# A change to a kernel

A Trainium2 kernel in raw Bass. Each change is traced through the code before it is run; then its result is given, and at the end why.

## The inputs

From the reference program:

~~~python
kernel_name = 'mk_adj_ffn_d2_adj_r2_0c82df'
~~~

The reference program's inputs, by name, type and shape:

~~~text
x: float32 [8, 1024, 128]
adj: int32 [8, 1024, 1024]
L0_gnn_W: float32 [256, 128]
L0_gnn_b: float32 [128]
L0_ffn_Wg: float32 [128, 8]
L0_ffn_bg: float32 [8]
L0_ffn_W1: float32 [8, 128, 512]
L0_ffn_b1: float32 [8, 512]
L0_ffn_W2: float32 [8, 512, 128]
L0_ffn_b2: float32 [8, 128]
L1_gnn_Wq: float32 [128, 128]
L1_gnn_Wk: float32 [128, 128]
L1_gnn_Wv: float32 [128, 128]
L1_gnn_Wo: float32 [128, 128]
L1_gnn_bo: float32 [128]
L1_ffn_router_w1: float32 [128, 64]
L1_ffn_router_b1: float32 [64]
L1_ffn_router_w2: float32 [64, 6]
L1_ffn_router_b2: float32 [6]
L1_ffn_expert_w1: float32 [6, 128, 128]
L1_ffn_expert_b1: float32 [6, 128]
L1_ffn_expert_w2: float32 [6, 128, 128]
L1_ffn_expert_b2: float32 [6, 128]
L1_ffn_expert_w3: float32 [6, 128, 128]
L1_ffn_expert_b3: float32 [6, 128]
~~~

## The kernel

This version passes the check below. Parts that the changes do not touch are left out, as marked.

~~~python
from contextlib import ExitStack
import concourse.bass as bass
from concourse import mybir
F32 = mybir.dt.float32
BF16 = mybir.dt.bfloat16
F16 = mybir.dt.float16
U8 = mybir.dt.uint8
I32 = mybir.dt.int32
U32 = mybir.dt.uint32
ALU = mybir.AluOpType
ACT = mybir.ActivationFunctionType
AX = mybir.AxisListType
GRAPHS, NODES, C = 8, 1024, 128
P = 128
TILES = NODES // P
HALF = 512
HTILES = HALF // P
SLOTS = 25
TOP = 32
ROUNDS = TOP // 8
ROWS = NODES + 1
E0, HID0 = 8, 512
HC = HID0 // P
E1, RH = 6, 64
EP = 8
HEADS, D = 8, 16
PARTS = 3
PAIRS = 6
QPART = [0, 1, 0, 1, 2, 0]
KPART = [0, 0, 1, 1, 0, 2]
SROWS = PAIRS * D
GH = 4
BIG = float(2 ** 30)
LOWEST = -3.0e38
EPS = 1e-5
ORDER0 = [(hf, e) for hf in range(2) for e in range(E0)]
FINDS_EARLY = 12
ORDER1 = [(hf, e) for hf in range(2) for e in range(E1)]
AHEAD = 2
UNITS_LATE = 4
def spread(main, extra):
    s, done = [], 0
    for n, step in enumerate(main):
        s.append(step)
        upto = (n + 1) * len(extra) // len(main)
        s += extra[done:upto]
        done = upto
    return s + extra[done:]
def schedule(att, unit, near, load):
# ... lines 50 to 52 left out
            scores.append(("mask", t))
            if t + 1 < TILES:
                scores.append(("load_mask", t + 1))
            scores += [("s", t, h) for h in range(HEADS)]
    finds = []
    if near:
        for t in range(AHEAD, TILES):
            finds += [("find", t, 0), ("find", t, 1)]
            if t + 2 < TILES:
                finds.insert(len(finds) - 1, ("load_adj", t + 2))
            finds.append(("pmax", t - AHEAD))
        finds += [("pmax", t) for t in range(TILES - AHEAD, TILES - 1)]
    def experts0(mine):
        s = []
        for k in range(len(mine) + 1):
            if k < len(mine):
                s += [("up0", mine[k], c) for c in range(HC)]
            if k > 0:
                s += [("down0", mine[k - 1], tt) for tt in range(HTILES)] + [("acc0", mine[k - 1])]
        return s
# ... lines 73 to 134 left out
    chain = []
# ... lines 136 to 146 left out
        chain += [("t0",)]
    if load:
        chain += [("next_adj", 0), ("next_adj", 1)]
    if unit:
        chain += [("v",), ("next_mask",)]
    if load:
        chain += [("load_x",), ("find", 0, 0)]
    if near:
        chain += [("cha", 0)]
    if load:
        chain += [("find", 0, 1)]
    if near:
        chain += [("chb", 0), ("chc", 0)]
    if load:
        chain += [("lnv", 0), ("ln", 0), ("store_x",), ("find", 1, 0), ("find", 1, 1)]
    experts1 = []
    if att:
        n1 = len(ORDER1)
        for k in range(n1 + 3):
            if k < n1:
                experts1.append(("u1", k))
# ... lines 168 to 179 left out
def signals(step):
    k = step[0]
    H = lambda *key: [("H", key, 1)]
    Y = lambda *key: [("Y", key, 1)]
# ... lines 184 to 200 left out
        return [(f"adj{step[1] % 2}", step, 16)]
    if k in ("load_mask", "next_mask"):
        return [("adjm", step, 16)]
    if k == "mask":
        return [("adjmf", step, 1)]
    if k == "find":
        return [("adjf", step, 1)] if step[2] == 0 else [("idx", step, 1)]
    if k == "pmax":
        return [(f"gat{step[1] % 2}", step, 16 * SLOTS), ("gf", step, 1), ("aggr", step, 1)]
    if k == "qT":
        return H("ta", 0) + H("ta", 1) + H("tq", 0) + H("tq", 1)
    if k == "qk":
        i = step[1]
        return (H("qk", i, 0) + H("qk", i, 1) + [("q1", ("q1", i, 0), 1), ("q1", ("q1", i, 1), 1),
                ("parts", step, 1), ("pd", step, 16), ("stack", step, 16 * PAIRS)])
# ... lines 216 to 252 left out
BANKS = {"A": 2, "H": 2, "Y": 2}
# ... lines 254 to 260 left out
        for step in self.steps:
# ... lines 262 to 274 left out
    def after(self, times):
        if times > 1:
            assert all((self.ring[n] - self.start["ring"].get(n, 0)) % BANKS[n] == 0 for n in self.ring)
        end = {n: self.start.get(n, 0) + times * c for n, c in self.count.items()}
        return {**self.start, **end, "ring": self.ring}
def graph_kernel(nc, x, adj, gW, gb, Wg, bg, W1, b1, W2, b2, Wq, Wk, Wv, Wo, bo,
                 rw1, rb1, rw2, rb2, ew1, eb1, ew2, eb2, ew3, eb3, out):
    ctx = ExitStack()
    with ctx:
        def sb(name, shape, dt=F32):
            return ctx.enter_context(nc.sbuf_tensor(name, shape, dt))
        def sem(name):
            return ctx.enter_context(nc.semaphore(name))
        table = nc.dram_tensor("table", (ROWS, C), F32, kind="Internal").ap()
        parts_dram = nc.dram_tensor("parts_dram", (2, PARTS, P, NODES), BF16, kind="Internal").ap()
# ... lines 290 to 302 left out
        EB1, EB2, RB1 = E0 * HC, E0 * HC + E1, E0 * HC + 2 * E1
        bias_diag = sb("bias_diag", [2 * TILES * EP, HTILES, C])
        ident = sb("ident", [P, P])
        identb = sb("identb", [P, P], BF16)
        countdown = sb("countdown", [P, NODES], F16)
        eidx = sb("eidx", [P, TILES, EP])
        pool_pad = sb("pool_pad", [1, 4])
        dve_pad = sb("dve_pad", [1, 4])
        xn0 = sb("xn0", [P, TILES, C])
        adj_sb = sb("adj_sb", [P, 2, NODES], I32)
        score = sb("score", [P, NODES], F16)
        top = sb("top", [P, 2, TOP])
        slot_idx = sb("slot_idx", [P, TILES, SLOTS], U32)
        floor = sb("floor", [P, TILES])
        keeps = [sb(f"keep{i}", [P, TILES]) for i in range(3)]
        G = sb("G", [P, 2, SLOTS, C])
        agg = sb("agg", [P, TILES, C])
        res_b = sb("res_b", [P, TILES, C])
        res_n = sb("res_n", [P, TILES, C])
        xn = sb("xn", [P, TILES, C])
        XT = sb("XT", [P, NODES])
        XT2 = sb("XT2", [P, NODES])
        XB = sb("XB", [P, NODES])
# ... lines 326 to 342 left out
        WT = sb("WT", [2 * TILES * EP, P])
# ... lines 344 to 346 left out
        HB = sb("HB", [P, 2, HC, HALF])
# ... lines 348 to 350 left out
        QS = sb("QS", [P, HEADS, NODES], BF16)
        KS = sb("KS", [P, HEADS, NODES], BF16)
        VS = sb("VS", [P, TILES, HEADS * (D + 1) + 32 - (D + 1)])
        VH = VS[:, :, 0:HEADS * (D + 1)].rearrange("p t (h e) -> p t h e", e=D + 1)
        parts = sb("parts", [P, PARTS, NODES], BF16)
        junk = parts[:, 0, :]
        MX = sb("MX", [P, HEADS, TILES])
# ... lines 358 to 363 left out
        XF = mask[:, 0:2, :].rearrange("p a n -> p (a n)").bitcast(F32)
        XQ = HB[:, 1, 0:2, :].rearrange("p a (t c) -> p (a t) c", c=C)
        rest = tmp
        CT = tmp
        ctxn = xn[:, 0:HTILES, :]
        ring_banks = {
            "A": [ctx.enter_context(nc.psum_tensor(f"PA{i}", [P, NODES], F32)) for i in range(2)],
            "H": [ctx.enter_context(nc.psum_tensor(f"PH{i}", [P, HALF], F32)) for i in range(2)],
            "Y": [ctx.enter_context(nc.psum_tensor(f"PY{i}", [P, HALF], F32)) for i in range(2)],
        }
        full = {f"{n}{i}": sem(f"psum_{n}{i}_full") for n, r in ring_banks.items() for i in range(len(r))}
        free = {f"{n}{i}": sem(f"psum_{n}{i}_free") for n, r in ring_banks.items() for i in range(len(r))}
        s_w = sem("weights_loaded")
        s_const = sem("constants_made")
        s_ident = sem("identity_zeroed")
        s_btp = sem("bias_transposed")
        s_bt = sem("bias_columns_copied")
        S = {name: sem(words) for name, words in {
            "var": "variance_ready", "sq": "deviation_ready", "xn0": "normed_input_ready",
            "xn": "normed_ready", "x1": "gnn_done", "xin": "x_loaded",
            "took": "residual_taken", "resx": "residual_loaded", "tab": "table_stored",
            "adj0": "adjacency_loaded0", "adj1": "adjacency_loaded1", "adjf": "adjacency_used",
            "adjm": "mask_adjacency_loaded", "adjmf": "mask_adjacency_used",
            "idx": "slot_indices_ready", "gat0": "neighbours_fetched0", "gat1": "neighbours_fetched1",
            "gf": "neighbours_used", "aggr": "aggregate_ready", "q1": "first_part_ready",
            "parts": "parts_ready", "pd": "parts_stored", "stack": "stacks_loaded",
            "dl": "router_input_ready", "ed": "router_exp_ready", "wts": "expert_weights_ready",
            "mp": "max_parts_ready", "ms": "max_rows_stacked", "out": "stored"}.items()}
        state = {n: 1 for n in free} | {"out": 16, "ring": {}}
        passes = []
        for g in range(-3, GRAPHS):
# ... lines 395 to 400 left out
        def over_passes(eng, body):
            for g, ps in passes:
                if g == 0:
                    with eng.Fori(0, GRAPHS - 3) as b:
                        body(ps, b, b)
                else:
                    body(ps, 0, g)
        def reached(ps, turn, name, key=None):
            here = ps.place[name, key] if key is not None else 0
            return turn * ps.count.get(name, 0) + (ps.start.get(name, 0) + here)
        def at(ps, turn, name, key=None):
            return S[name], reached(ps, turn, name, key)
        def psum(ps, key):
            return ring_banks[ps.bank[key][0]][int(ps.bank[key][1])]
        def ring_place(ps, turn, key):
            name = ps.bank[key]
            return name, turn * ps.count[name] + (ps.start[name] + ps.place["bank", key])
        def is_free(ps, turn, key):
            name, v = ring_place(ps, turn, key)
            return free[name], v - 1
        def is_taken(ps, turn, key):
            name, v = ring_place(ps, turn, key)
            return free[name], v
        def is_full(ps, turn, key):
            name, v = ring_place(ps, turn, key)
            return full[name], v - 1
        def filled(ps, key):
            return full[ps.bank[key]], 1
        def emptied(ps, key):
            return free[ps.bank[key]], 1
# ... lines 431 to 437 left out
        def held_by(eng, pad, pool=False):
            if pool:
                eng.tensor_tensor(pad[0:1, 0:1], pad[0:1, 1:2], pad[0:1, 2:3], ALU.add)
                eng.drain()
            else:
                eng.memset(pad[0:1, 0:1], 0.0)
# ... lines 444 to 463 left out
        N_LOADS = 16 * (len(loads) + len(late_loads))
        N_CONST = 6
        @block.sync
        def _(sp):
            sp.wait_ge(s_const, N_CONST)
            sp.dma_start(table[NODES:ROWS, :], zrows).then_inc(S["out"], 16)
            def body(ps, turn, b):
                for step in ps.steps:
                    kind = step[0]
                    if kind == "load_x":
                        if ps.near:
                            sp.wait_ge(*is_taken(ps, turn, ("xn", 1)))
                        sp.dma_start(xn0[:, :, :], x_v[b + 3, :, :, :]).then_inc(S["xin"], 16)
                    elif kind == "load_w":
                        for dst, src in loads + late_loads:
                            sp.dma_start(dst, src).then_inc(s_w, 16)
                    elif kind == "load_res":
                        if ps.unit:
                            sp.wait_ge(*at(ps, turn, "took", ("take",)))
                        sp.dma_start(res_n[:, :, :], x_v[b + 2, :, :, :]).then_inc(S["resx"], 16)
                    elif kind == "store_x":
                        sp.wait_ge(*at(ps, turn, "xn0", ("ln", 0)))
                        sp.dma_start(table[0:NODES, :].rearrange("(t p) c -> p t c", p=P),
                                     xn0[:, :, :]).then_inc(S["tab"], 16)
                    elif kind == "load_adj":
                        t = step[1]
                        sp.wait_ge(*at(ps, turn, "adjf", ("find", t - 2, 0) if t - 2 >= AHEAD else None))
                        sp.dma_start(adj_sb[:, t % 2, :], adj_v[b + 2, t, :, :]).then_inc(S[f"adj{t % 2}"], 16)
                    elif kind == "next_adj":
                        t = step[1]
                        if ps.near:
                            sp.wait_ge(*at(ps, turn, "adjf", ("find", TILES - 2 + t, 0)))
                        sp.dma_start(adj_sb[:, t, :], adj_v[b + 3, t, :, :]).then_inc(S[f"adj{t}"], 16)
                    elif kind == "load_mask":
                        t = step[1]
                        sp.wait_ge(*at(ps, turn, "adjmf", ("mask", t - 1)))
                        sp.dma_start(adjm[:, :], adj_v[b, t, :, :]).then_inc(S["adjm"], 16)
                    elif kind == "next_mask":
                        if ps.att:
                            sp.wait_ge(*at(ps, turn, "adjmf", ("mask", TILES - 1)))
                        sp.dma_start(adjm[:, :], adj_v[b + 1, 0, :, :]).then_inc(S["adjm"], 16)
                    elif kind == "qk":
                        i = step[1]
                        sp.wait_ge(*at(ps, turn, "parts", step))
                        sp.dma_start(parts_dram[i, :, :, :].rearrange("k p n -> p k n"),
                                     parts[:, :, :]).then_inc(S["pd"], 16)
                        sp.wait_ge(*at(ps, turn, "pd", step))
                        stack, which = ((QS, QPART), (KS, KPART))[i]
                        for j, k in enumerate(which):
                            sp.dma_start(stack[D * j:D * j + D, :, :],
                                         parts_v[i, k, :, :, :]).then_inc(S["stack"], 16)
                    elif kind == "mT":
                        sp.wait_ge(*is_taken(ps, turn, ("mT", 1)))
                        for k in range(PARTS):
                            sp.dma_start(QS[SROWS + k:SROWS + k + 1, :, :].rearrange("o h n -> o (h n)"),
                                         mT[0:HEADS * TILES, k, :]).then_inc(S["ms"], 16)
                    elif kind == "store":
                        sp.wait_ge(*is_taken(ps, turn, ("y1", len(ORDER1) - 1)))
                        sp.dma_start(out_v[b, :, :, :], res_f).then_inc(S["out"], 16)
            over_passes(sp, body)
            sp.wait_ge(S["out"], 16 * GRAPHS + 16)
        @block.gpsimd
        def _(pool):
            pool.memset(ident[:, :], 0.0).then_inc(s_ident, 1)
            pool.memset(identb[:, :], 0.0).then_inc(s_ident, 1)
            pool.memset(pool_pad[:, :], 0.0).then_inc(s_ident, 1)
            pool.memset(tmp[:, 0:2 * P], 0.0).then_inc(s_const, 1)
            pool.memset(bias_diag[:, :, :], 0.0).then_inc(s_const, 1)
            pool.iota(countdown[:, :], pattern=[[-1, NODES]], base=NODES, channel_multiplier=0,
                      allow_small_or_imprecise_dtypes=True).then_inc(s_const, 1)
            pool.iota(eidx[:, :, :], pattern=[[0, TILES], [1, EP]], base=0, channel_multiplier=0,
                      allow_small_or_imprecise_dtypes=True).then_inc(s_const, 1)
            pool.wait_ge(s_ident, 3)
            for m in (ident, identb):
                pool.affine_select(out=m[:, :], in_=m[:, :], compare_op=ALU.not_equal, fill=1.0,
                                   base=0, pattern=[[-1, P]], channel_multiplier=1).then_inc(s_const, 1)
            pool.wait_ge(s_const, N_CONST)
            pool.wait_ge(S["out"], 16)
            def body(ps, turn, b):
                if ps.near:
                    pool.wait_ge(*at(ps, turn, "tab"))
                    for t in range(TILES):
                        pool.wait_ge(*at(ps, turn, "idx", ("find", t, 1) if t >= AHEAD else None))
                        held_by(pool, pool_pad, True)
                        if t >= 2:
                            pool.wait_ge(*at(ps, turn, "gf", ("pmax", t - 2)))
                            held_by(pool, pool_pad, True)
                        for s in range(SLOTS):
                            pool.indirect_dma_start(
                                G[:, t % 2, s, :], None, table,
                                bass.IndirectOffsetOnAxis(slot_idx[:, t, s:s + 1], axis=0),
                                bounds_check=ROWS - 1, oob_is_err=False).then_inc(S[f"gat{t % 2}"], 16)
            over_passes(pool, body)
        @block.vector
        def _(dve):
            def settle(ins):
                dve.drain()
                return ins
            def moments(ps, turn, i):
                if i == 0:
                    dve.wait_ge(*at(ps, turn, "xin", ("load_x",)))
                src = (xn0, res_n, res_b, res_b)[i]
                for t in range(TILES):
                    dve.bn_stats(st[:, t, :], src[:, t, :])
                dve.drain()
                for t in range(TILES):
                    dve.bn_aggr(mv[:, t, :], st[:, t, :])
                dve.drain()
                settle(dve.tensor_scalar(sd[:, :], mv[:, :, 1], EPS, None, ALU.add).then_inc(S["var"], 1))
            def norm(ps, turn, step):
                i = step[1]
# ... lines 575 to 586 left out
                if i == 2:
                    dve.drain()
                    for t in range(TILES):
                        ins = dve.tensor_scalar(XQ[:, t, :], xn[:, t, :], keeps[1][:, t:t + 1], None, ALU.mult)
                ins.then_inc(S["xn0" if i == 0 else "xn"], 1)
                dve.drain()
            def find(ps, turn, t, part):
                tp = top[:, t % 2, :]
                if part == 0:
                    dve.wait_ge(*at(ps, turn, f"adj{t % 2}", ("load_adj" if t >= AHEAD else "next_adj", t)))
                    settle(dve.scalar_tensor_tensor(out=score[:, :], in0=adj_sb[:, t % 2, :], scalar=0,
                                                    in1=countdown[:, :], op0=ALU.not_equal,
                                                    op1=ALU.mult).then_inc(S["adjf"], 1))
                for r in (range(0, 2) if part == 0 else range(2, ROUNDS)):
                    settle(dve.max(tp[:, 8 * r:8 * r + 8], score[:, :]))
                    if r < ROUNDS - 1:
                        settle(dve.match_replace(score[:, :], tp[:, 8 * r:8 * r + 8], score[:, :], 0.0))
                if part == 1:
                    dve.tensor_scalar(slot_idx[:, t, :], tp[:, 0:SLOTS], -1.0, float(NODES),
                                      ALU.mult, ALU.add).then_inc(S["idx"], 1)
                    dve.tensor_scalar(keeps[2][:, t:t + 1], tp[:, 0:1], 0.0, None, ALU.is_gt)
                    settle(dve.tensor_scalar(floor[:, t:t + 1], tp[:, SLOTS:SLOTS + 1], 0.0, LOWEST,
                                             ALU.is_gt, ALU.mult))
            def pool_max(ps, turn, t):
                dve.wait_ge(*at(ps, turn, f"gat{t % 2}", ("pmax", t)))
                settle(dve.tensor_reduce(out=agg[:, t, :], in_=G[:, t % 2, :, :].rearrange("p s c -> p c s"),
                                         axis=AX.X, op=ALU.max).then_inc(S["gf"], 1))
                settle(dve.tensor_scalar(agg[:, t, :], agg[:, t, :], floor[:, t:t + 1], None,
                                         ALU.max).then_inc(S["aggr"], 1))
            def gnn_add(ps, turn):
                dve.wait_ge(*at(ps, turn, "resx", ("load_res",)))
                held_by(dve, dve_pad)
                for hf in range(2):
                    key = ("gnn", hf)
                    dve.wait_ge(*is_full(ps, turn, key))
                    y = psum(ps, key)[:, :].rearrange("p (t c) -> p t c", c=C)
                    tm = tmp[:, :].rearrange("p (t c) -> p t c", c=C)
                    ins = dve.tensor_tensor(tm, y, gb_b[:, :].unsqueeze(1).to_broadcast([P, HTILES, C]), ALU.add)
                    ins.then_inc(*emptied(ps, key))
                    dve.drain()
                    ins = dve.scalar_tensor_tensor(out=res_n[:, htiles[hf], :], in0=tm, scalar=0.0,
                                                   in1=res_n[:, htiles[hf], :], op0=ALU.max, op1=ALU.add)
                    if hf == 1:
                        ins.then_inc(S["x1"], 1)
                    dve.drain()
            def two_best(ps, turn, step):
                layer = step[1]
                if layer == 0:
                    dve.wait_ge(*is_full(ps, turn, ("lg0",)))
                    ins = dve.tensor_tensor(lg[:, :, 0:E0],
                                            psum(ps, ("lg0",))[:, 0:TILES * E0].rearrange("p (t e) -> p t e", e=E0),
                                            bg_b[:, :].unsqueeze(1).to_broadcast([P, TILES, E0]), ALU.add)
                    ins.then_inc(*emptied(ps, ("lg0",)))
                    dve.drain()
                    values = lg
                else:
                    dve.wait_ge(*is_full(ps, turn, ("lg1",)))
                    ins = dve.tensor_tensor(lg[:, :, 0:E1],
                                            psum(ps, ("lg1",))[:, 0:TILES * E1].rearrange("p (t e) -> p t e", e=E1),
# ... lines 646 to 670 left out
            def weigh(ps, turn, step):
                layer = step[1]
                dve.wait_ge(*at(ps, turn, "ed", ("cha", layer)))
                settle(dve.tensor_scalar(w1st[:, :], ed[:, :], 1.0, None, ALU.add))
                settle(dve.reciprocal(w1st[:, :], w1st[:, :]))
                settle(dve.tensor_tensor(w2nd[:, :], ed[:, :], w1st[:, :], ALU.mult))
                for i, w in enumerate((w1st, w2nd)):
                    dve.tensor_tensor(pick[:, i, :, :], pick[:, i, :, :],
                                      w[:, :].unsqueeze(2).to_broadcast([P, TILES, EP]), ALU.mult)
                dve.drain()
                settle(dve.tensor_tensor(wts[layer][:, layer * TILES:(layer + 1) * TILES, :], pick[:, 0, :, :], pick[:, 1, :, :],
                                         ALU.add).then_inc(S["wts"], 1))
# ... lines 683 to 697 left out
            def combine(ps, turn, layer, i):
                hf, e = (ORDER0, ORDER1)[layer][i]
                res = (res_n, res_f)[layer]
                key = (f"y{layer}", i)
                dve.wait_ge(*is_full(ps, turn, key))
                for tt in range(HTILES):
                    t = hf * HTILES + tt
                    ins = dve.scalar_tensor_tensor(out=res[:, t, :], in0=psum(ps, key)[:, tt * C:(tt + 1) * C],
                                                   scalar=wts[layer][:, layer * TILES + t, e:e + 1], in1=res[:, t, :],
                                                   op0=ALU.mult, op1=ALU.add)
                ins.then_inc(*emptied(ps, key))
                dve.drain()
            def split_parts(ps, turn, i):
                for hf in range(2):
                    cols = half[hf]
                    key = ("qk", i, hf)
                    dve.wait_ge(*at(ps, turn, "q1", ("q1", i, hf)))
                    ins = dve.tensor_tensor(rest[:, :], psum(ps, key)[:, :], parts[:, 0, cols], ALU.subtract)
                    ins.then_inc(*emptied(ps, key))
                    dve.drain()
                    settle(dve.tensor_copy(parts[:, 1, cols], rest[:, :]))
# ... lines 719 to 723 left out
            for bank in free.values():
                dve.memset(dve_pad[:, 0:1], 0.0).then_inc(bank, 1)
                dve.drain()
            dve.memset(VS[:, :, :], 0.0)
            dve.memset(KS[SROWS:SROWS + PARTS, :, :], 1.0)
            dve.memset(mparts[:, :, :], 0.0)
            dve.memset(lg[:, :, :], -1.0)
            dve.memset(pr_sb[:, :, :], -1.0)
            for w in wts:
                dve.memset(w[:, :, :], 0.0)
            for k in keeps:
                dve.memset(k[:, :], 0.0)
            dve.drain()
            dve.memset(VH[:, :, :, D:D + 1], 1.0)
            dve.drain()
            def body(ps, turn, b):
                for step in ps.steps:
                    kind = step[0]
                    if kind == "lnv":
                        moments(ps, turn, step[1])
                    elif kind == "ln":
                        norm(ps, turn, step)
                    elif kind == "bias":
                        dve.wait_ge(s_btp, 1)
                        settle(dve.tensor_copy(bias_T[:, :], ring_banks["Y"][0][:, 0:P]).then_inc(s_bt, 1))
                    elif kind == "find":
                        find(ps, turn, step[1], step[2])
                    elif kind == "pmax":
                        pool_max(ps, turn, step[1])
                    elif kind == "gnn_add":
                        gnn_add(ps, turn)
                    elif kind == "cha":
                        two_best(ps, turn, step)
# ... lines 757 to 813 left out
                    elif kind == "fin":
                        _, qh, g = step
                        key = ("av", qh, g)
                        dve.wait_ge(*is_full(ps, turn, key))
                        dve.tensor_copy(CT[:, :], psum(ps, key)[:, :]).then_inc(*emptied(ps, key))
                        dve.drain()
                        key = ("ctx", qh, g)
                        dve.wait_ge(*is_full(ps, turn, key))
                        c4 = psum(ps, key)[:, :].rearrange("p (q h d) -> p q h d", h=GH, d=32)
                        settle(dve.reciprocal(rden[:, :, :], c4[:, :, :, D]))
                        cn = ctxn[:, :, g * GH * D:(g + 1) * GH * D].rearrange("p q (h d) -> p q h d", d=D)
                        ins = dve.tensor_tensor(cn, c4[:, :, :, 0:D],
                                                rden[:, :, :].unsqueeze(3).to_broadcast([P, HTILES, GH, D]), ALU.mult)
                        ins.then_inc(*emptied(ps, key))
                        dve.drain()
                    elif kind == "proj":
                        qh = step[1]
                        key = ("proj", qh)
                        dve.wait_ge(*is_full(ps, turn, key))
                        y = psum(ps, key)[:, :].rearrange("p (t c) -> p t c", c=C)
                        ins = dve.tensor_tensor(res_b[:, htiles[qh], :], res_b[:, htiles[qh], :], y, ALU.add)
                        ins.then_inc(*emptied(ps, key))
                        dve.drain()
                        settle(dve.tensor_tensor(res_b[:, htiles[qh], :], res_b[:, htiles[qh], :],
                                                 bo_b[:, :].unsqueeze(1).to_broadcast([P, HTILES, C]), ALU.add))
            over_passes(dve, body)
        @block.scalar
        def _(act):
            def copy_out(dst, ps, turn, key):
                act.wait_ge(*is_full(ps, turn, key))
                act.activation(dst, psum(ps, key)[:, :], ACT.Copy).then_inc(*emptied(ps, key))
            def body(ps, turn, b):
                for step in ps.steps:
                    kind = step[0]
                    if kind == "lnv":
                        act.wait_ge(*at(ps, turn, "var", ("ln", step[1])))
                        act.activation(sq[:, :], sd[:, :], ACT.Sqrt).then_inc(S["sq"], 1)
                    elif kind == "gnn":
                        for hf in range(2):
                            copy_out(XT[:, half[hf]], ps, turn, ("xn", hf))
                            copy_out(XT2[:, half[hf]], ps, turn, ("agg", hf))
# ... lines 855 to 859 left out
                    elif kind == "qk":
                        i = step[1]
                        for hf in range(2):
                            key = ("qk", i, hf)
                            act.wait_ge(*is_full(ps, turn, key))
                            if i == 1 and hf == 0:
                                act.wait_ge(*at(ps, turn, "pd", ("qk", 0)))
                            act.activation(parts[:, 0, half[hf]], psum(ps, key)[:, :],
                                           ACT.Copy).then_inc(S["q1"], 1)
                    elif kind == "v":
                        for hf in range(2):
                            key = ("v", hf)
                            act.wait_ge(*is_full(ps, turn, key))
                            act.activation(VH[:, htiles[hf], :, 0:D],
                                                   psum(ps, key)[:, :].rearrange("p (t h d) -> p t h d", h=HEADS, d=D),
                                                   ACT.Copy).then_inc(*emptied(ps, key))
                    elif kind == "t0":
                        for hf in range(2):
# ... lines 878 to 900 left out
                    elif kind == "t1":
                        for hf in range(2):
                            copy_out(XF[:, half[hf]], ps, turn, ("t1", hf))
                        for hf in range(2):
                            key = ("r1", hf)
                            act.wait_ge(*is_full(ps, turn, key))
                            act.activation(XT2[0:RH, half[hf]], psum(ps, key)[0:RH, :], ACT.Relu,
                                                   bias=bias_T[0:RH, RB1:RB1 + 1]).then_inc(*emptied(ps, key))
                    elif kind in ("u1", "u2"):
                        j = step[1]
                        hf, e = ORDER1[j]
                        act.wait_ge(*is_full(ps, turn, step))
                        k, col = (0, EB1) if kind == "u1" else (2, EB2)
                        act.activation(HB[:, 0, k + j % 2, :], psum(ps, step)[:, :], ACT.Relu,
                                               bias=bias_T[:, col + e:col + e + 1]).then_inc(*emptied(ps, step))
            over_passes(act, body)
        @block.tensor
        def _(pe):
            def transposes(ps, turn, key, src, hf):
                pe.wait_ge(*is_free(ps, turn, key))
                for tt in range(HTILES):
                    ins = pe.transpose(psum(ps, key)[:, tt * P:(tt + 1) * P], src[:, hf * HTILES + tt, :], ident[:, :])
                ins.then_inc(*filled(ps, key))
            def rows_times(ps, turn, key, srcT, hf, weight):
                pe.wait_ge(*is_free(ps, turn, key))
                for tt in range(HTILES):
                    t = hf * HTILES + tt
                    ins = pe.matmul(psum(ps, key)[:, tt * C:(tt + 1) * C], srcT[:, t * P:(t + 1) * P], weight,
                                    start=True, stop=True)
                ins.then_inc(*filled(ps, key))
            def body(ps, turn, b):
                for step in ps.steps:
                    kind = step[0]
                    if kind == "bias":
                        pe.wait_ge(s_w, N_LOADS)
                        pe.wait_ge(s_const, N_CONST)
                        pe.transpose(ring_banks["Y"][0][:, 0:P], bias_rows, ident[:, :]).then_inc(s_btp, 1)
                        pe.wait_ge(s_bt, 1)
                    elif kind == "gnn":
                        pe.wait_ge(*at(ps, turn, "xn0"))
                        pe.wait_ge(*at(ps, turn, "aggr", ("pmax", TILES - 1)))
                        for hf in range(2):
                            transposes(ps, turn, ("xn", hf), xn0, hf)
                            transposes(ps, turn, ("agg", hf), agg, hf)
                            pe.wait_ge(*is_taken(ps, turn, ("xn", hf)))
                            pe.wait_ge(*is_taken(ps, turn, ("agg", hf)))
                            key = ("gnn", hf)
                            pe.wait_ge(*is_free(ps, turn, key))
                            for tt in range(HTILES):
                                t = hf * HTILES + tt
                                o = psum(ps, key)[:, tt * C:(tt + 1) * C]
                                pe.matmul(o, XT[:, t * P:(t + 1) * P], gW_sb[:, 0, :], start=True, stop=False)
                                ins = pe.matmul(o, XT2[:, t * P:(t + 1) * P], gW_sb[:, 1, :], start=False, stop=True)
                            ins.then_inc(*filled(ps, key))
                    elif kind == "qT":
                        pe.wait_ge(*at(ps, turn, "xn", ("ln", 2)))
                        for hf in range(2):
                            transposes(ps, turn, ("ta", hf), xn, hf)
# ... lines 959 to 1125 left out
_INS = ['x', 'adj', 'L0_gnn_W', 'L0_gnn_b', 'L0_ffn_Wg', 'L0_ffn_bg', 'L0_ffn_W1', 'L0_ffn_b1', 'L0_ffn_W2',
# ... lines 1127 to 1129 left out
def kernel(**inputs):
# ... lines 1131 to 1135 left out
    for name in _INS:
        a = np.ascontiguousarray(inputs[name])
        arrays[f"in_{name}"] = a
        args.append(nc.dram_tensor(f"in_{name}", a.shape, mybir.dt.from_np(a.dtype), kind="ExternalInput").ap())
    out = nc.dram_tensor("out_x", (GRAPHS, NODES, C), F32, kind="ExternalOutput").ap()
# ... lines 1141 to 1144 left out
~~~

## The check

Each version is built for the chip and then run in the instruction-level simulator with its race detector on. The run must end, and the outputs must be finite and agree with the reference within bounds. A version can fail by a data race, a semaphore race, a deadlock, NaN or inf, wrong values, a read of memory that it has not written, or a refusal by the build. The simulator fills memory that was never written with NaN and refuses most reads of bytes that still belong to an earlier tile.

## Change 1, to the kernel above

~~~diff
--- before.py
+++ after.py
@@ -34,8 +34,9 @@
 LOWEST = -3.0e38
 EPS = 1e-5
 ORDER0 = [(hf, e) for hf in range(2) for e in range(E0)]
-FINDS_EARLY = 12
+FINDS_EARLY = 14
 ORDER1 = [(hf, e) for hf in range(2) for e in range(E1)]
+CLASS_SLOTS = (8, 16)
 AHEAD = 2
 UNITS_LATE = 4
 def spread(main, extra):
@@ -56,11 +57,14 @@
             scores += [("s", t, h) for h in range(HEADS)]
     finds = []
     if near:
+        finds.append(("deg", AHEAD))
         for t in range(AHEAD, TILES):
-            finds += [("find", t, 0), ("find", t, 1)]
+            finds.append(("find", t))
             if t + 2 < TILES:
-                finds.insert(len(finds) - 1, ("load_adj", t + 2))
+                finds.append(("load_adj", t + 2))
             finds.append(("pmax", t - AHEAD))
+            if t + 1 < TILES:
+                finds.append(("deg", t + 1))
         finds += [("pmax", t) for t in range(TILES - AHEAD, TILES - 1)]
     def experts0(mine):
         s = []
@@ -150,15 +154,15 @@
     if unit:
         chain += [("v",), ("next_mask",)]
     if load:
-        chain += [("load_x",), ("find", 0, 0)]
+        chain += [("load_x",), ("deg", 0)]
     if near:
         chain += [("cha", 0)]
     if load:
-        chain += [("find", 0, 1)]
+        chain += [("find", 0)]
     if near:
         chain += [("chb", 0), ("chc", 0)]
     if load:
-        chain += [("lnv", 0), ("ln", 0), ("store_x",), ("find", 1, 0), ("find", 1, 1)]
+        chain += [("lnv", 0), ("ln", 0), ("store_x",), ("deg", 1), ("find", 1)]
     experts1 = []
     if att:
         n1 = len(ORDER1)
@@ -204,9 +208,11 @@
     if k == "mask":
         return [("adjmf", step, 1)]
     if k == "find":
-        return [("adjf", step, 1)] if step[2] == 0 else [("idx", step, 1)]
+        return [("adjf", step, 1), ("idx", step, 1)]
+    if k == "deg":
+        return H(*step) + [("dg", step, 1), ("cat", step, 1)]
     if k == "pmax":
-        return [(f"gat{step[1] % 2}", step, 16 * SLOTS), ("gf", step, 1), ("aggr", step, 1)]
+        return [(f"gat{step[1] % 2}", step, 16 * SLOTS), ("aggr", step, 1)]
     if k == "qT":
         return H("ta", 0) + H("ta", 1) + H("tq", 0) + H("tq", 1)
     if k == "qk":
@@ -306,11 +312,19 @@
         identb = sb("identb", [P, P], BF16)
         countdown = sb("countdown", [P, NODES], F16)
         eidx = sb("eidx", [P, TILES, EP])
+        ones = sb("ones", [P, 1])
+        less = sb("less", [P, 2])
         pool_pad = sb("pool_pad", [1, 4])
         dve_pad = sb("dve_pad", [1, 4])
         xn0 = sb("xn0", [P, TILES, C])
         adj_sb = sb("adj_sb", [P, 2, NODES], I32)
         score = sb("score", [P, NODES], F16)
+        edges = sb("edges", [P, NODES], U8)
+        degree = sb("degree", [P, 1])
+        excess = sb("excess", [P, 2])
+        above = sb("above", [1, 2])
+        above_sum = sb("above_sum", [1, 1])
+        degree_class = sb("degree_class", [1, TILES], I32)
         top = sb("top", [P, 2, TOP])
         slot_idx = sb("slot_idx", [P, TILES, SLOTS], U32)
         floor = sb("floor", [P, TILES])
@@ -376,6 +390,7 @@
         s_w = sem("weights_loaded")
         s_const = sem("constants_made")
         s_ident = sem("identity_zeroed")
+        s_made = sem("vector_constants_made")
         s_btp = sem("bias_transposed")
         s_bt = sem("bias_columns_copied")
         S = {name: sem(words) for name, words in {
@@ -385,7 +400,7 @@
             "adj0": "adjacency_loaded0", "adj1": "adjacency_loaded1", "adjf": "adjacency_used",
             "adjm": "mask_adjacency_loaded", "adjmf": "mask_adjacency_used",
             "idx": "slot_indices_ready", "gat0": "neighbours_fetched0", "gat1": "neighbours_fetched1",
-            "gf": "neighbours_used", "aggr": "aggregate_ready", "q1": "first_part_ready",
+            "dg": "degree_excess_ready", "cat": "degree_class_ready", "aggr": "aggregate_ready", "q1": "first_part_ready",
             "parts": "parts_ready", "pd": "parts_stored", "stack": "stacks_loaded",
             "dl": "router_input_ready", "ed": "router_exp_ready", "wts": "expert_weights_ready",
             "mp": "max_parts_ready", "ms": "max_rows_stacked", "out": "stored"}.items()}
@@ -487,12 +502,12 @@
                                      xn0[:, :, :]).then_inc(S["tab"], 16)
                     elif kind == "load_adj":
                         t = step[1]
-                        sp.wait_ge(*at(ps, turn, "adjf", ("find", t - 2, 0) if t - 2 >= AHEAD else None))
+                        sp.wait_ge(*at(ps, turn, "adjf", ("find", t - 2) if t - 2 >= AHEAD else None))
                         sp.dma_start(adj_sb[:, t % 2, :], adj_v[b + 2, t, :, :]).then_inc(S[f"adj{t % 2}"], 16)
                     elif kind == "next_adj":
                         t = step[1]
                         if ps.near:
-                            sp.wait_ge(*at(ps, turn, "adjf", ("find", TILES - 2 + t, 0)))
+                            sp.wait_ge(*at(ps, turn, "adjf", ("find", TILES - 2 + t)))
                         sp.dma_start(adj_sb[:, t, :], adj_v[b + 3, t, :, :]).then_inc(S[f"adj{t}"], 16)
                     elif kind == "load_mask":
                         t = step[1]
@@ -543,16 +558,31 @@
                 if ps.near:
                     pool.wait_ge(*at(ps, turn, "tab"))
                     for t in range(TILES):
-                        pool.wait_ge(*at(ps, turn, "idx", ("find", t, 1) if t >= AHEAD else None))
+                        pool.wait_ge(*at(ps, turn, "idx", ("find", t) if t >= AHEAD else None))
                         held_by(pool, pool_pad, True)
                         if t >= 2:
-                            pool.wait_ge(*at(ps, turn, "gf", ("pmax", t - 2)))
+                            pool.wait_ge(*at(ps, turn, "aggr", ("pmax", t - 2)))
                             held_by(pool, pool_pad, True)
-                        for s in range(SLOTS):
+                        def fetch(s, times=1):
                             pool.indirect_dma_start(
                                 G[:, t % 2, s, :], None, table,
                                 bass.IndirectOffsetOnAxis(slot_idx[:, t, s:s + 1], axis=0),
-                                bounds_check=ROWS - 1, oob_is_err=False).then_inc(S[f"gat{t % 2}"], 16)
+                                bounds_check=ROWS - 1, oob_is_err=False).then_inc(S[f"gat{t % 2}"], 16 * times)
+                        few, some = CLASS_SLOTS
+                        which = pool.value_load(degree_class[0:1, t:t + 1], min_val=0, max_val=2)
+                        for s in range(few - 2):
+                            fetch(s)
+                        with pool.If(which < 1):
+                            fetch(few - 2, (SLOTS - few + 2) // 2)
+                            fetch(few - 1, (SLOTS - few + 3) // 2)
+                        with pool.If(which > 0):
+                            for s in range(few - 2, some - 1):
+                                fetch(s)
+                            with pool.If(which < 2):
+                                fetch(some - 1, SLOTS - some + 1)
+                            with pool.If(which > 1):
+                                for s in range(some - 1, SLOTS):
+                                    fetch(s)
             over_passes(pool, body)
         @block.vector
         def _(dve):
@@ -590,27 +620,45 @@
                         ins = dve.tensor_scalar(XQ[:, t, :], xn[:, t, :], keeps[1][:, t:t + 1], None, ALU.mult)
                 ins.then_inc(S["xn0" if i == 0 else "xn"], 1)
                 dve.drain()
-            def find(ps, turn, t, part):
+            def find(ps, turn, t):
                 tp = top[:, t % 2, :]
-                if part == 0:
-                    dve.wait_ge(*at(ps, turn, f"adj{t % 2}", ("load_adj" if t >= AHEAD else "next_adj", t)))
-                    settle(dve.scalar_tensor_tensor(out=score[:, :], in0=adj_sb[:, t % 2, :], scalar=0,
-                                                    in1=countdown[:, :], op0=ALU.not_equal,
-                                                    op1=ALU.mult).then_inc(S["adjf"], 1))
-                for r in (range(0, 2) if part == 0 else range(2, ROUNDS)):
-                    settle(dve.max(tp[:, 8 * r:8 * r + 8], score[:, :]))
-                    if r < ROUNDS - 1:
-                        settle(dve.match_replace(score[:, :], tp[:, 8 * r:8 * r + 8], score[:, :], 0.0))
-                if part == 1:
-                    dve.tensor_scalar(slot_idx[:, t, :], tp[:, 0:SLOTS], -1.0, float(NODES),
-                                      ALU.mult, ALU.add).then_inc(S["idx"], 1)
-                    dve.tensor_scalar(keeps[2][:, t:t + 1], tp[:, 0:1], 0.0, None, ALU.is_gt)
-                    settle(dve.tensor_scalar(floor[:, t:t + 1], tp[:, SLOTS:SLOTS + 1], 0.0, LOWEST,
-                                             ALU.is_gt, ALU.mult))
+                few, some = CLASS_SLOTS
+                dve.wait_ge(*at(ps, turn, "cat", ("deg", t)))
+                held_by(dve, dve_pad[:, 2:3])
+                which = dve.value_load(degree_class[0:1, t:t + 1], min_val=0, max_val=2)
+                dve.wait_ge(*at(ps, turn, f"adj{t % 2}", ("load_adj" if t >= AHEAD else "next_adj", t)))
+                dve.scalar_tensor_tensor(out=score[:, :], in0=adj_sb[:, t % 2, :], scalar=0,
+                                         in1=countdown[:, :], op0=ALU.not_equal,
+                                         op1=ALU.mult).then_inc(S["adjf"], 1)
+                settle(dve.memset(tp[:, few:TOP], 0.0))
+                settle(dve.max(tp[:, 0:few], score[:, :]))
+                with dve.If(which > 0):
+                    settle(dve.match_replace(score[:, :], tp[:, 0:few], score[:, :], 0.0))
+                    settle(dve.max(tp[:, few:some], score[:, :]))
+                    with dve.If(which > 1):
+                        for r in range(some // 8, ROUNDS):
+                            settle(dve.match_replace(score[:, :], tp[:, 8 * r - 8:8 * r], score[:, :], 0.0))
+                            settle(dve.max(tp[:, 8 * r:8 * r + 8], score[:, :]))
+                dve.tensor_scalar(slot_idx[:, t, :], tp[:, 0:SLOTS], -1.0, float(NODES),
+                                  ALU.mult, ALU.add).then_inc(S["idx"], 1)
+                dve.tensor_scalar(keeps[2][:, t:t + 1], tp[:, 0:1], 0.0, None, ALU.is_gt)
+                settle(dve.tensor_scalar(floor[:, t:t + 1], tp[:, SLOTS:SLOTS + 1], 0.0, LOWEST,
+                                         ALU.is_gt, ALU.mult))
             def pool_max(ps, turn, t):
+                few, some = CLASS_SLOTS
                 dve.wait_ge(*at(ps, turn, f"gat{t % 2}", ("pmax", t)))
-                settle(dve.tensor_reduce(out=agg[:, t, :], in_=G[:, t % 2, :, :].rearrange("p s c -> p c s"),
-                                         axis=AX.X, op=ALU.max).then_inc(S["gf"], 1))
+                held_by(dve, dve_pad[:, 2:3])
+                which = dve.value_load(degree_class[0:1, t:t + 1], min_val=0, max_val=2)
+                def most(slots):
+                    settle(dve.tensor_reduce(out=agg[:, t, :], in_=G[:, t % 2, 0:slots, :].rearrange("p s c -> p c s"),
+                                             axis=AX.X, op=ALU.max))
+                with dve.If(which < 1):
+                    most(few)
+                with dve.If(which > 0):
+                    with dve.If(which < 2):
+                        most(some)
+                    with dve.If(which > 1):
+                        most(SLOTS)
                 settle(dve.tensor_scalar(agg[:, t, :], agg[:, t, :], floor[:, t:t + 1], None,
                                          ALU.max).then_inc(S["aggr"], 1))
             def gnn_add(ps, turn):
@@ -728,13 +776,16 @@
             dve.memset(KS[SROWS:SROWS + PARTS, :, :], 1.0)
             dve.memset(mparts[:, :, :], 0.0)
             dve.memset(lg[:, :, :], -1.0)
+            dve.memset(ones[:, :], 1.0)
+            for i in range(2):
+                dve.memset(less[:, i:i + 1], -float(CLASS_SLOTS[i]))
             dve.memset(pr_sb[:, :, :], -1.0)
             for w in wts:
                 dve.memset(w[:, :, :], 0.0)
             for k in keeps:
                 dve.memset(k[:, :], 0.0)
             dve.drain()
-            dve.memset(VH[:, :, :, D:D + 1], 1.0)
+            dve.memset(VH[:, :, :, D:D + 1], 1.0).then_inc(s_made, 1)
             dve.drain()
             def body(ps, turn, b):
                 for step in ps.steps:
@@ -747,7 +798,7 @@
                         dve.wait_ge(s_btp, 1)
                         settle(dve.tensor_copy(bias_T[:, :], ring_banks["Y"][0][:, 0:P]).then_inc(s_bt, 1))
                     elif kind == "find":
-                        find(ps, turn, step[1], step[2])
+                        find(ps, turn, step[1])
                     elif kind == "pmax":
                         pool_max(ps, turn, step[1])
                     elif kind == "gnn_add":
@@ -842,10 +893,25 @@
             def copy_out(dst, ps, turn, key):
                 act.wait_ge(*is_full(ps, turn, key))
                 act.activation(dst, psum(ps, key)[:, :], ACT.Copy).then_inc(*emptied(ps, key))
+            act.wait_ge(s_made, 1)
             def body(ps, turn, b):
                 for step in ps.steps:
                     kind = step[0]
-                    if kind == "lnv":
+                    if kind == "deg":
+                        t = step[1]
+                        act.wait_ge(*at(ps, turn, f"adj{t % 2}", ("load_adj" if t >= AHEAD else "next_adj", t)))
+                        act.activation(edges[:, :], adj_sb[:, t % 2, :], ACT.Abs, accum_out=degree[:, :])
+                        act.drain()
+                        for i in range(2):
+                            ins = act.activation(excess[:, i:i + 1], degree[:, :], ACT.Relu, bias=less[:, i:i + 1])
+                        ins.then_inc(S["dg"], 1)
+                        act.wait_ge(*is_full(ps, turn, step))
+                        act.activation(above[:, :], psum(ps, step)[0:1, 0:2], ACT.Sign,
+                                       accum_out=above_sum[:, :]).then_inc(*emptied(ps, step))
+                        act.drain()
+                        act.activation(degree_class[0:1, t:t + 1], above_sum[:, :], ACT.Copy).then_inc(S["cat"], 1)
+                        act.drain()
+                    elif kind == "lnv":
                         act.wait_ge(*at(ps, turn, "var", ("ln", step[1])))
                         act.activation(sq[:, :], sd[:, :], ACT.Sqrt).then_inc(S["sq"], 1)
                     elif kind == "gnn":
@@ -931,7 +997,12 @@
             def body(ps, turn, b):
                 for step in ps.steps:
                     kind = step[0]
-                    if kind == "bias":
+                    if kind == "deg":
+                        pe.wait_ge(*at(ps, turn, "dg", step))
+                        pe.wait_ge(*is_free(ps, turn, step))
+                        pe.matmul(psum(ps, step)[0:1, 0:2], ones[:, :], excess[:, :],
+                                  start=True, stop=True).then_inc(*filled(ps, step))
+                    elif kind == "bias":
                         pe.wait_ge(s_w, N_LOADS)
                         pe.wait_ge(s_const, N_CONST)
                         pe.transpose(ring_banks["Y"][0][:, 0:P], bias_rows, ident[:, :]).then_inc(s_btp, 1)
~~~

### Trace

1. The hunks in order.
- Constants: `FINDS_EARLY` goes from 12 to 14; `CLASS_SLOTS = (8, 16)` is new.
- `schedule`: `("find", t, 0/1)` becomes one `("find", t)`, and each tile gets a `("deg", t)` step. The chain gets `deg` 0 and 1.
- `signals`: find gives `adjf` and `idx`; `deg` takes one H bank and gives `dg` and `cat`; `gf` goes.
- Buffers: `ones`, `less`, `edges`, `degree`, `excess`, `above`, `above_sum`, `degree_class`.
- Semaphores: `s_made`, `dg`, `cat`.
- Sync: key renames only.
- Pool: the wait on `gf` becomes one on `aggr`; a register load and branches choose 8, 16 or 25 fetches.
- Vector: `find` and `pool_max` branch on the class; new constant memsets.
- Scalar: `deg` arithmetic. Tensor: a [1, 2] matmul per `deg`.

2. Schedule length. Old `finds`: 12 find halves, 4 loads, 7 pmax, 23 entries. New: 1 + 6 finds + 4 loads + 6 pmax + 5 deg + 1 pmax = 23. The first 14 entries are deg 2, three groups of four for t = 2, 3, 4, then find 5. `load_adj` 7 comes next and waits for find 5, which is earlier. The use of `FINDS_EARLY` is left out, so only the order inside `finds` counts here, and it is sound.

3. Class arithmetic. `ACT.Abs` over a row with `accum_out=degree` gives the edge count for 0/1 adjacency, and an overcount for larger integers, which only raises the class. `Relu(degree - 8)` and `Relu(degree - 16)` fill the two columns of `excess`. The matmul `ones` [128,1] by `excess` [128,2] gives a [1,2] sum over the partitions, and the sum of two `Sign` results is 0, 1 or 2. Class 0 therefore means that no row exceeds 8, and class 1 that none exceeds 16. The row count 16 itself has excess 0, which fits 16 slots. Values and shapes agree.

4. Are the new operands written before their reads? `less` and `ones` are set before `dve.drain()` and then `dve.memset(VH...).then_inc(s_made, 1)`. Scalar begins with `act.wait_ge(s_made, 1)`. Tensor reads `ones` only after `dg`, which Scalar raises after that wait. `degree` to `excess` has `act.drain()` between, and so does `above_sum` to `degree_class`. The increment on the second `excess` write covers the first, since the ScalarE queue is strict FIFO. The next deg's `excess` write follows `is_full`, so the earlier matmul has finished reading. `edges` and `above` are never read. Closed.

5. Does `adj_sb` gain a reader that its reload does not wait for? Scalar reads slot t % 2 in deg t. The reload waits `adjf` of `("find", t - 2)` or `("find", TILES - 2 + t)`. Find begins with `dve.wait_ge(*at(ps, turn, "cat", ("deg", t)))`, and `cat` comes after the read on Scalar. So `adjf` covers both readers.

6. `degree_class[t]` is rewritten one graph later. Can Vector or Pool still need the old value? For t = 0, deg 0 waits the `next_adj` 0 load, which waits find 6. Find 6 follows pmax 0 on Vector, and pmax 0 waited for gathers that Pool issued after its own load of cell 0. For t = 1, `next_adj` 1 waits find 7, after pmax 1. For t = 2, `load_adj` 2 waits find 0 and 1 of that graph, which follow find 6 and pmax 2. For t = 7, `load_adj` 7 waits find 5 of the later graph; the old pmax 7 precedes it on Vector. All ordered.

7. Does Pool see the class written? It waits `idx` of `("find", t)`, raised on Vector after `cat`; for t below 2 the key is `None`, whose count includes finds 0 and 1 of the previous pass. The load comes after `held_by`. Yes.

8. Gather counts: `pmax` expects 16 × 25 = 400.
- Class 0: s = 0..5 gives 6; slot 6 gives 19 // 2 = 9; slot 7 gives 20 // 2 = 10; total 25.
- Class 1: 6, then s = 6..14 gives 9, then slot 15 gives 25 − 16 + 1 = 10; total 25.
- Class 2: 6 + 9 + s = 15..24, 10 more; total 25.

The Trainium skill's DMA page says that for a larger multiple of 16 Pool adds the excess, possibly apart from the data. Could 400 be met before a row lands? Every DMA's own 16 is part of the exact total, and tile t + 2 on that semaphore is issued only after `aggr` of pmax t. So 400 needs all of them.

9. Are unfetched slots read? `most(8)`, `most(16)` and `most(25)` read `0:slots`, exactly those fetched. The `G` slot is reused after `aggr`, raised later on Vector than the reduce, so dropping `gf` loses no order. No printed line still uses `gf`.

10. Values of `top`. `dve.memset(tp[:, few:TOP], 0.0)` clears 8..31. Class 0 fills 0..7; class 1 replaces those and fills 8..15; class 2 runs r = 2, 3, replacing the previous eight each time. The score write has no drain of its own, but the drain after the memset stands before `dve.max`. In classes 0 and 1 `tp[:, 25]` is 0, giving floor 0; the old code had 0 there too, since no row had 26 edges. Rows with fewer edges than the fetched slots read the pad row; a row that fills all of them lacks the pad row, but the floor of 0 dominates a zero or lowest pad. Same result.

11. PSUM ring. `deg` adds 8 H banks per full pass (6 in `finds`, 2 in the chain), even, so the assertion on `BANKS[n]` = 2 holds. Scalar reads the bank after `is_full` and frees it once; Tensor waits `is_free`.

12. A cycle? Scalar in deg 0 waits find 6 through `next_adj`; find 6 needs deg 6. The old find 0 on Vector needed find 6 earlier in the list too, and deg 6 precedes find 6. Tensor's deg waits only for Scalar's same step and an earlier holder of the bank. Scalar's `is_full` wait comes after it raises `dg`. If `lg0` holds that bank, `cha` on Vector does not wait for deg 0, as find 0 now follows `cha`. No cycle in the printed lines; some of `schedule` and `signals` is left out.

13. Legality. The matmul writes 2 fp32 columns in PSUM; Scalar and not Pool reads them. Pool loads the class from SBUF. SBUF grows about 1.1 KiB. Register use of the many `value_load` calls cannot be judged from the page.

14. No fault was found. The riskiest new access is Pool's and Vector's read of `degree_class` across graphs; the `cat` wait in `find` and the `adjf` waits on the reloads close it. The gather totals, 25 in each branch, are the other delicate place, and they balance. The forecast is a pass, with some doubt left for registers and unseen schedule lines.

Verdict before the run: it passes the check (chance of passing: 79 in 100).

### Result

The version passed the check.

## Why change 1 passed

A near version read memory that it had not written, or went out of bounds:

~~~text
RuntimeError: Attempt to read data for sbuf tensor less (id: 25) accessed memory that's uninitialized
~~~

From that version to this one:

~~~diff
--- before.py
+++ after.py
@@ -391,4 +391,5 @@
         s_const = sem("constants_made")
         s_ident = sem("identity_zeroed")
+        s_made = sem("vector_constants_made")
         s_btp = sem("bias_transposed")
         s_bt = sem("bias_columns_copied")
@@ -785,5 +786,5 @@
                 dve.memset(k[:, :], 0.0)
             dve.drain()
-            dve.memset(VH[:, :, :, D:D + 1], 1.0)
+            dve.memset(VH[:, :, :, D:D + 1], 1.0).then_inc(s_made, 1)
             dve.drain()
             def body(ps, turn, b):
@@ -893,4 +894,5 @@
                 act.wait_ge(*is_full(ps, turn, key))
                 act.activation(dst, psum(ps, key)[:, :], ACT.Copy).then_inc(*emptied(ps, key))
+            act.wait_ge(s_made, 1)
             def body(ps, turn, b):
                 for step in ps.steps:
~~~

The place that broke in the near version is the Scalar engine's first use of `less`. Vector writes it with `dve.memset(less[:, i:i + 1], -float(CLASS_SLOTS[i]))`; Scalar reads it as `bias=less[:, i:i + 1]` in the `deg` step. These are separate instruction streams, so without a semaphore nothing makes the memset come first. The `deg` step's only wait ahead of that read is on the adjacency load, which in the first pass says nothing about Vector.

The passing version places `.then_inc(s_made, 1)` on the `VH` memset, which follows a `dve.drain()` standing after the `less` and `ones` memsets. Scalar issues `act.wait_ge(s_made, 1)` before its body. Tensor's read of `ones` is covered through `dg`, which Scalar raises only after that wait.

The near version differs only in lacking the semaphore, the increment and the wait. Its message names `less` as uninitialized. It does not name the reading instruction, but `less` is new in this change and the bias operand is the only read of it that the diff adds.

The rule is that engines synchronize only through semaphores, which the Trainium skill's architecture page states; that memory never written is refused comes from the message and the check.

The trace in hindsight. The forecast was right. Step 4 decided it: it named the two writes, the drain, the increment and Scalar's wait; the increment and the wait are what the near version lacks, with the semaphore itself. Step 14 ranked `degree_class` and the gather totals as riskier, while the near run broke on `less`. The gather totals, 25 times 16 on the semaphore in each branch, the 23 entries and the 8 H banks recount correctly.

The result settles, for the simulator, the doubts about register use in step 13 and about a cycle in step 12. Step 12 leaned on left-out parts of `schedule` and `signals`, and step 6 on the unprinted place of pmax 7. Behaviour on a chip: not run.

To carry over. When a change gives another engine a constant that Vector writes once at start-up, check for a semaphore wait on the reading engine that follows the drained write; a wait on an unrelated DMA does not order it.
